# First block of the GNN and MoE kernel: edge-index preparation moved ahead of layer norm, and a two-tile lag for the linear-layer consumers

A Trainium2 kernel in raw Bass, reviewed for correctness before it was run.

## The reference

~~~python
import numpy as np
import jax
import jax.numpy as jnp
def _softmax(x, axis=-1):
    return jax.nn.softmax(x, axis=axis)
def _gelu(x):
    return jax.nn.gelu(x, approximate=True)
def _silu(x):
    return jax.nn.silu(x)
def _sigmoid(x):
    return jax.nn.sigmoid(x)
def _layernorm(x, axis=-1, eps=1e-05):
    m = jnp.mean(x, axis=axis, keepdims=True)
    v = jnp.var(x, axis=axis, keepdims=True)
    return (x - m) / jnp.sqrt(v + eps)
def _scatter_add(tgt, idx, src, axis=0):
    return tgt.at[idx].add(src)
def _segment_sum(src, seg, n):
    return jax.ops.segment_sum(src, seg, n)
kernel_name = 'mk_gnn_ffn_d1_gnn_r8_9b589e'
def setup_inputs(seed: int=0):
    np.random.seed(seed)
    _w = jnp.asarray
    def _rec_inputs():
        import jax
        import jax.numpy as jnp
        _gk = jax.random.key(seed)
        x = -0.000202 + 1 * jax.random.normal(jax.random.fold_in(_gk, 1), (6250, 256), jnp.float32)
        src = jax.random.randint(jax.random.fold_in(_gk, 2), (200000,), 0, 6250, jnp.int32)
        dst = jax.random.randint(jax.random.fold_in(_gk, 3), (200000,), 0, 6250, jnp.int32)
        _o = jnp.argsort(dst, stable=True)
        src = src[_o]
        dst = dst[_o]
        edge_attr_4 = 0.00121237 + 1.00026 * jax.random.normal(jax.random.fold_in(_gk, 12), (200000, 4), jnp.float32)
        edge_attr_8 = jax.random.uniform(jax.random.fold_in(_gk, 13), (200000, 8), jnp.float32, 0.0, 1)
        node_vec1 = jax.random.uniform(jax.random.fold_in(_gk, 14), (6250, 1), jnp.float32, 0.0, 1)
        return (x, src, dst, edge_attr_4, edge_attr_8, node_vec1)
    x, src, dst, edge_attr_4, edge_attr_8, node_vec1 = _rec_inputs()
    def _L0_gnn_setup():
        import jax, jax.numpy as jnp
        import numpy as np
        N = 3125
        E = 50000
        MUL = 64
        NB = 8
        RN = 64
        NUM_NEIGH = 16.0
        INV_SQRT3 = 1.0 / np.sqrt(3.0)
        def _forward(node_input, node_attr, edge_attr, edge_length_embedded, W_sc0, W_sc1, W_lin1_0, W_lin1_1, fc_w0, fc_w1, W_lin2_0, W_lin2_1, edge_src, edge_dst):
            Nn = node_input.shape[0]
            z = node_attr
            x0 = node_input[:, :MUL]
            x1 = node_input[:, MUL:].reshape(Nn, MUL, 3)
            inv_m = 1.0 / np.sqrt(MUL)
            s0 = x0 @ W_sc0 * z * inv_m
            s1 = jnp.einsum('nuc,uv->nvc', x1, W_sc1) * z[:, :, None] * inv_m
            h0 = x0 @ W_lin1_0 * z * inv_m
            h1 = jnp.einsum('nuc,uv->nvc', x1, W_lin1_1) * z[:, :, None] * inv_m
            hid = jax.nn.silu(edge_length_embedded @ fc_w0 / np.sqrt(NB))
            w = hid @ fc_w1 / np.sqrt(RN)
            wA, wB, wC, wD = (w[:, :MUL], w[:, MUL:2 * MUL], w[:, 2 * MUL:3 * MUL], w[:, 3 * MUL:])
            xs0 = h0[edge_src]
            xs1 = h1[edge_src]
            sh0 = edge_attr[:, :1]
            sh1 = edge_attr[:, 1:4]
            midA = wA * xs0 * sh0
            midD = wD * jnp.einsum('euc,ec->eu', xs1, sh1) * INV_SQRT3
            midB = (wB * xs0)[:, :, None] * sh1[:, None, :]
            midC = wC[:, :, None] * xs1 * sh0[:, None, :]
            mid0 = jnp.concatenate([midA, midD], axis=1)
            mid1 = jnp.concatenate([midB, midC], axis=1)
            inv_nb = 1.0 / np.sqrt(NUM_NEIGH)
            y0 = jax.ops.segment_sum(mid0, edge_dst, num_segments=Nn) * inv_nb
            y1 = jax.ops.segment_sum(mid1.reshape(mid1.shape[0], -1), edge_dst, num_segments=Nn).reshape(Nn, 2 * MUL, 3) * inv_nb
            inv_2m = 1.0 / np.sqrt(2 * MUL)
            o0 = y0 @ W_lin2_0 * z * inv_2m
            o1 = jnp.einsum('nuc,uv->nvc', y1, W_lin2_1) * z[:, :, None] * inv_2m
            c_s = np.float32(np.sin(np.pi / 8.0))
            c_x = np.float32(np.cos(np.pi / 8.0))
            out0 = c_s * s0 + c_x * o0
            out1 = c_s * s1 + c_x * o1
            return jnp.concatenate([out0, out1.reshape(Nn, 3 * MUL)], axis=1)
        key = jax.random.key(seed)
        ks = jax.random.split(key, 14)
        f32 = jnp.float32
        return {'node_input': jax.random.normal(ks[0], (N, 4 * MUL), f32), 'node_attr': jnp.ones((N, 1), f32), 'edge_src': jax.random.randint(ks[1], (E,), 0, N, dtype=jnp.int32), 'edge_dst': jax.random.randint(ks[2], (E,), 0, N, dtype=jnp.int32), 'edge_attr': jax.random.normal(ks[3], (E, 4), f32), 'edge_length_embedded': jax.random.uniform(ks[4], (E, NB), f32), 'W_sc0': jax.random.normal(ks[5], (MUL, MUL), f32), 'W_sc1': jax.random.normal(ks[6], (MUL, MUL), f32), 'W_lin1_0': jax.random.normal(ks[7], (MUL, MUL), f32), 'W_lin1_1': jax.random.normal(ks[8], (MUL, MUL), f32), 'fc_w0': jax.random.normal(ks[9], (NB, RN), f32), 'fc_w1': jax.random.normal(ks[10], (RN, 4 * MUL), f32), 'W_lin2_0': jax.random.normal(ks[11], (2 * MUL, MUL), f32), 'W_lin2_1': jax.random.normal(ks[12], (2 * MUL, MUL), f32)}
    _L0_gnn_all = _L0_gnn_setup()
    _L0_gnn_in = {k: v for k, v in _L0_gnn_all.items() if k in ('W_sc0', 'W_sc1', 'W_lin1_0', 'W_lin1_1', 'fc_w0', 'fc_w1', 'W_lin2_0', 'W_lin2_1')}
    del _L0_gnn_all
    def _L0_ffn_setup():
        import jax, jax.numpy as jnp
        import numpy as np
        NUM_EXPERTS = 8
        TOP_K = 2
        B, S, D = (8, 1024, 256)
        def _moe(tokens, router_w, w1, b1, w2, b2):
            N = tokens.shape[0]
            E = router_w.shape[0]
            logits = tokens.astype(jnp.float32) @ router_w.astype(jnp.float32).T
            probs = jax.nn.softmax(logits, axis=-1)
            rw, re = jax.lax.top_k(probs, TOP_K)
            if TOP_K > 1:
                rw = rw / jnp.maximum(rw.sum(-1, keepdims=True), 1e-12)
            rw = rw.astype(tokens.dtype)
            combine = jnp.zeros((N, E), tokens.dtype).at[jnp.arange(N)[:, None], re].set(rw)
            out = tokens
            for e in range(E):
                h = jax.nn.gelu(tokens @ w1[e] + b1[e], approximate=False)
                y = h @ w2[e] + b2[e]
                out = out + combine[:, e:e + 1] * y
            return out
        key = jax.random.key(seed)
        ks = jax.random.split(key, 4)
        scale = 1.0 / np.sqrt(D).astype(np.float32)
        return {'input_embeddings': jax.random.normal(ks[0], (B, S, D), jnp.float32), 'router_w': jax.random.normal(ks[1], (NUM_EXPERTS, D), jnp.float32) * scale, 'w1': jax.random.normal(ks[2], (NUM_EXPERTS, D, D), jnp.float32) * scale, 'b1': jnp.zeros((NUM_EXPERTS, D), jnp.float32), 'w2': jax.random.normal(ks[3], (NUM_EXPERTS, D, D), jnp.float32) * scale, 'b2': jnp.zeros((NUM_EXPERTS, D), jnp.float32)}
    _L0_ffn_all = _L0_ffn_setup()
    _L0_ffn_in = {k: v for k, v in _L0_ffn_all.items() if k in ('router_w', 'w1', 'b1', 'w2', 'b2')}
    del _L0_ffn_all
    return {'x': x, 'src': src, 'dst': dst, 'edge_attr_4': edge_attr_4, 'edge_attr_8': edge_attr_8, 'node_vec1': node_vec1, 'L0_gnn_W_sc0': _L0_gnn_in['W_sc0'], 'L0_gnn_W_sc1': _L0_gnn_in['W_sc1'], 'L0_gnn_W_lin1_0': _L0_gnn_in['W_lin1_0'], 'L0_gnn_W_lin1_1': _L0_gnn_in['W_lin1_1'], 'L0_gnn_fc_w0': _L0_gnn_in['fc_w0'], 'L0_gnn_fc_w1': _L0_gnn_in['fc_w1'], 'L0_gnn_W_lin2_0': _L0_gnn_in['W_lin2_0'], 'L0_gnn_W_lin2_1': _L0_gnn_in['W_lin2_1'], 'L0_ffn_router_w': _L0_ffn_in['router_w'], 'L0_ffn_w1': _L0_ffn_in['w1'], 'L0_ffn_b1': _L0_ffn_in['b1'], 'L0_ffn_w2': _L0_ffn_in['w2'], 'L0_ffn_b2': _L0_ffn_in['b2']}
def reference(x, src, dst, edge_attr_4, edge_attr_8, node_vec1, L0_gnn_W_sc0, L0_gnn_W_sc1, L0_gnn_W_lin1_0, L0_gnn_W_lin1_1, L0_gnn_fc_w0, L0_gnn_fc_w1, L0_gnn_W_lin2_0, L0_gnn_W_lin2_1, L0_ffn_router_w, L0_ffn_w1, L0_ffn_b1, L0_ffn_w2, L0_ffn_b2):
    import jax
    import jax.numpy as jnp
    def _L0_gnn_ref(node_input, node_attr, edge_src, edge_dst, edge_attr, edge_length_embedded, W_sc0, W_sc1, W_lin1_0, W_lin1_1, fc_w0, fc_w1, W_lin2_0, W_lin2_1):
        import jax, jax.numpy as jnp
        import numpy as np
        N = 3125
        E = 50000
        MUL = 64
        NB = 8
        RN = 64
        NUM_NEIGH = 16.0
        INV_SQRT3 = 1.0 / np.sqrt(3.0)
        def _forward(node_input, node_attr, edge_attr, edge_length_embedded, W_sc0, W_sc1, W_lin1_0, W_lin1_1, fc_w0, fc_w1, W_lin2_0, W_lin2_1, edge_src, edge_dst):
            Nn = node_input.shape[0]
            z = node_attr
            x0 = node_input[:, :MUL]
            x1 = node_input[:, MUL:].reshape(Nn, MUL, 3)
            inv_m = 1.0 / np.sqrt(MUL)
            s0 = x0 @ W_sc0 * z * inv_m
            s1 = jnp.einsum('nuc,uv->nvc', x1, W_sc1) * z[:, :, None] * inv_m
            h0 = x0 @ W_lin1_0 * z * inv_m
            h1 = jnp.einsum('nuc,uv->nvc', x1, W_lin1_1) * z[:, :, None] * inv_m
            hid = jax.nn.silu(edge_length_embedded @ fc_w0 / np.sqrt(NB))
            w = hid @ fc_w1 / np.sqrt(RN)
            wA, wB, wC, wD = (w[:, :MUL], w[:, MUL:2 * MUL], w[:, 2 * MUL:3 * MUL], w[:, 3 * MUL:])
            xs0 = h0[edge_src]
            xs1 = h1[edge_src]
            sh0 = edge_attr[:, :1]
            sh1 = edge_attr[:, 1:4]
            midA = wA * xs0 * sh0
            midD = wD * jnp.einsum('euc,ec->eu', xs1, sh1) * INV_SQRT3
            midB = (wB * xs0)[:, :, None] * sh1[:, None, :]
            midC = wC[:, :, None] * xs1 * sh0[:, None, :]
            mid0 = jnp.concatenate([midA, midD], axis=1)
            mid1 = jnp.concatenate([midB, midC], axis=1)
            inv_nb = 1.0 / np.sqrt(NUM_NEIGH)
            y0 = jax.ops.segment_sum(mid0, edge_dst, num_segments=Nn) * inv_nb
            y1 = jax.ops.segment_sum(mid1.reshape(mid1.shape[0], -1), edge_dst, num_segments=Nn).reshape(Nn, 2 * MUL, 3) * inv_nb
            inv_2m = 1.0 / np.sqrt(2 * MUL)
            o0 = y0 @ W_lin2_0 * z * inv_2m
            o1 = jnp.einsum('nuc,uv->nvc', y1, W_lin2_1) * z[:, :, None] * inv_2m
            c_s = np.float32(np.sin(np.pi / 8.0))
            c_x = np.float32(np.cos(np.pi / 8.0))
            out0 = c_s * s0 + c_x * o0
            out1 = c_s * s1 + c_x * o1
            return jnp.concatenate([out0, out1.reshape(Nn, 3 * MUL)], axis=1)
        return _forward(node_input, node_attr, edge_attr, edge_length_embedded, W_sc0, W_sc1, W_lin1_0, W_lin1_1, fc_w0, fc_w1, W_lin2_0, W_lin2_1, edge_src, edge_dst)
    def _L0_ffn_ref(input_embeddings, router_w, w1, b1, w2, b2):
        import jax, jax.numpy as jnp
        import numpy as np
        NUM_EXPERTS = 8
        TOP_K = 2
        B, S, D = (8, 1024, 256)
        def _moe(tokens, router_w, w1, b1, w2, b2):
            N = tokens.shape[0]
            E = router_w.shape[0]
            logits = tokens.astype(jnp.float32) @ router_w.astype(jnp.float32).T
            probs = jax.nn.softmax(logits, axis=-1)
            rw, re = jax.lax.top_k(probs, TOP_K)
            if TOP_K > 1:
                rw = rw / jnp.maximum(rw.sum(-1, keepdims=True), 1e-12)
            rw = rw.astype(tokens.dtype)
            combine = jnp.zeros((N, E), tokens.dtype).at[jnp.arange(N)[:, None], re].set(rw)
            out = tokens
            for e in range(E):
                h = jax.nn.gelu(tokens @ w1[e] + b1[e], approximate=False)
                y = h @ w2[e] + b2[e]
                out = out + combine[:, e:e + 1] * y
            return out
        b, s, d = input_embeddings.shape
        tokens = input_embeddings.reshape(b * s, d)
        return _moe(tokens, router_w, w1, b1, w2, b2).reshape(b, s, d)
    x = x + _L0_gnn_ref(_layernorm(x, axis=-1), node_vec1, src, dst, edge_attr_4, edge_attr_8, L0_gnn_W_sc0, L0_gnn_W_sc1, L0_gnn_W_lin1_0, L0_gnn_W_lin1_1, L0_gnn_fc_w0, L0_gnn_fc_w1, L0_gnn_W_lin2_0, L0_gnn_W_lin2_1)
    x = x + _L0_ffn_ref(_layernorm(x, axis=-1)[None], L0_ffn_router_w, L0_ffn_w1, L0_ffn_b1, L0_ffn_w2, L0_ffn_b2)[0]
    return x
_drawn_inputs = setup_inputs
def setup_inputs(seed=0):
    import zlib
    import numpy as np
    out = dict(_drawn_inputs(seed))
    spreads = {'L0_ffn_b1': (0.0, 0.329), 'L0_ffn_b2': (0.0, 0.1)}
    factors = {}
    for name, (base, spread) in spreads.items():
        noise = np.random.default_rng([zlib.crc32(name.encode()), seed]).standard_normal(out[name].shape)
        drawn = base * np.exp(spread * noise) if base else spread * noise
        out[name] = jnp.asarray(drawn.astype(out[name].dtype))
    for name, factor in factors.items():
        out[name] = (out[name] * factor).astype(out[name].dtype)
    return out
~~~

## The kernel before

This version passed the check below.

Parts that the change does not touch are left out, as marked.

~~~python
from contextlib import ExitStack
import numpy as np
import concourse.bass as bass
from concourse import mybir
F32 = mybir.dt.float32
I32 = mybir.dt.int32
U32 = mybir.dt.uint32
ALU = mybir.AluOpType
ACT = mybir.ActivationFunctionType
AX = mybir.AxisListType
P = 128
N, E = 6250, 200000
MUL, NB, RN = 64, 8, 64
D = 4 * MUL
Y = 2 * D
NT = -(-N // P)
NPAD = NT * P
SUBS, QS = 4, 4
WIN = QS * P
GROUP = SUBS * WIN
GT = SUBS * QS
NG = -(-E // GROUP)
EPAD = NG * GROUP
RANKS = P // SUBS
NE, TOPK = 8, 2
CH = 512
EPS = 1e-5
SKIP = 1.0e6
C_S = float(np.float32(np.sin(np.pi / 8.0)))
C_X = float(np.float32(np.cos(np.pi / 8.0)))
INV_M = 1.0 / np.sqrt(MUL)
OUT_SCALE = float(C_X / np.sqrt(2 * MUL) / np.sqrt(16.0) / np.sqrt(RN))
INV_SQRT3 = float(1.0 / np.sqrt(3.0))
def since(eng, sem, value):
    if not isinstance(value, int) or value > 0:
        eng.wait_ge(sem, value)
def in_pairs(eng, count, body):
    body(0, 0, 0)
    body(1, 1, 0)
    with eng.Fori(1, count // 2) as i:
        body(2 * i, 0, i)
        body(2 * i + 1, 1, i)
# ... lines 43 to 51 left out
def gnn_moe(nc, x, z, src, dst, dst_nat, firsts, sh, e8, w_sc0, w_sc1, w_l10, w_l11, fc0, fc1, w_l20, w_l21,
            router_t, w1, b1, w2, b2, out):
    h_table = nc.dram_tensor("h_table", (NPAD, D), F32, kind="Internal").ap()
    y_sums = nc.dram_tensor("y_sums", (NPAD, Y), F32, kind="Internal").ap()
    comb_rows = nc.dram_tensor("comb_rows", (NE, NPAD), F32, kind="Internal").ap()
    with ExitStack() as whole:
        def sb(name, shape, dt=F32, ctx=whole):
            return ctx.enter_context(nc.sbuf_tensor(name, shape, dt))
        windows = ExitStack()
        X = sb("X", [P, NT, D])
        zcol = sb("zcol", [P, NT])
        ident = sb("ident", [P, P])
        ones = sb("ones", [P, P])
        mean = sb("mean", [P, NT])
        rstd = sb("rstd", [P, NT])
        eps_col = sb("eps_col", [P, 1])
        riota = sb("riota", [P, SUBS, RANKS], ctx=windows)
# ... lines 69 to 72 left out
        rank = sb("rank", [P, NG * GT], ctx=windows)
        dst_i = sb("dst_i", [P, NG * GT], I32, ctx=windows)
        flag = sb("flag", [1, 1], I32, windows)
        def stats_to_rstd(dve, st, tmp, chain, sqrt_in, sqrt_out):
            m1, q1, m2, q2 = st[:, :, 1], st[:, :, 2], st[:, :, 4], st[:, :, 5]
            chain.then(dve.tensor_tensor(mean[:, :], m1, m2, ALU.add))
            chain.then(dve.tensor_tensor(tmp[:, :], m1, m2, ALU.subtract))
            chain.then(dve.tensor_scalar(mean[:, :], mean[:, :], 0.5, None, ALU.mult))
            chain.then(dve.scalar_tensor_tensor(tmp[:, :], tmp[:, :], D / 4.0, tmp[:, :], ALU.mult, ALU.mult))
            chain.then(dve.tensor_tensor(tmp[:, :], tmp[:, :], q1, ALU.add))
            dve.tensor_tensor(tmp[:, :], tmp[:, :], q2, ALU.add).then_inc(sqrt_in, 1)
            dve.wait_ge(sqrt_out, 1)
            chain.then(dve.reciprocal(rstd[:, :], rstd[:, :]))
        with ExitStack() as c1:
            def s1(name, shape, dt=F32):
                return sb(name, shape, dt, c1)
            def sem(name):
                return c1.enter_context(nc.semaphore(name))
            CHUNKS, PER = 7, NT // 7
            st = s1("st", [P, NT, 6])
            tmp = s1("tmp", [P, NT])
            wlin = s1("wlin", [P, 2, 2 * P])
            xn = [s1(f"xn{u}", [P, 4, MUL]) for u in range(2)]
            xnT = [s1(f"xnT{u}", [P, 2 * P]) for u in range(2)]
            hrow = [s1(f"hrow{u}", [P, 2, P]) for u in range(2)]
            z_h = s1("z_h", [P, NT])
            z_s = s1("z_s", [P, NT])
            dst_a = s1("dst_a", [NG, GROUP + 1], I32)
            diff = s1("diff", [NG, GROUP])
            base_i = s1("base_i", [P, 2, SUBS], I32)
            base_f = s1("base_f", [P, 2, SUBS])
            bad = s1("bad", [P, 4])
            diag = s1("diag", [P, NG, SUBS])
            spread = s1("spread", [P, 2, SUBS, RANKS])
            rcol = s1("rcol", [P, 1])
            next_col = s1("next_col", [P, NG])
            bad_f = s1("bad_f", [1, 1])
            tps = [c1.enter_context(nc.psum_tensor(f"tps{u}", [P, 512], F32)) for u in range(2)]
            lin_ps, sc_ps = ([c1.enter_context(nc.psum_tensor(f"{name}{u}", [P, 512], F32)) for u in range(2)] for name in ("lin_ps", "sc_ps"))
            base_ps = c1.enter_context(nc.psum_tensor("base_ps", [P, 512], F32))
            col_ps = c1.enter_context(nc.psum_tensor("col_ps", [P, 512], F32))
            x_in = [sem(f"x_in{c}") for c in range(CHUNKS)]
            w_in, z_in, dst_in = sem("w_in"), sem("z_in"), sem("dst_in")
            w_zero, pool_const = sem("w_zero"), sem("pool_const")
            pool_step = sem("pool_step")
            dve_step, var_ready, std_ready = sem("dve_step"), sem("var_ready"), sem("std_ready")
            const_ready, z_ready = sem("const_ready"), sem("z_ready")
            xn_ready, tr_ready, xnT_ready, lin_ready = sem("xn_ready"), sem("tr_ready"), sem("xnT_ready"), sem("lin_ready")
            h_ready, x_done = sem("h_ready"), sem("x_done")
            h_out = [sem(f"h_out{u}") for u in range(2)]
            spread_ready, spread_ps, bad_ready = sem("spread_ready"), sem("spread_ps"), sem("bad_ready")
            with nc.Block() as block:
                @block.sync
                def _(sp):
                    xt = x.rearrange("(t p) d -> p t d", p=P)
                    for c in range(CHUNKS):
                        sp.dma_start(X[:, c * PER:(c + 1) * PER, :], xt[:, c * PER:(c + 1) * PER, :]).then_inc(x_in[c], 16)
                    def store(t, u, _k):
                        sp.wait_ge(h_ready, t + 1)
                        sp.dma_start(h_table[bass.ds(t * P, P), :], hrow[u][:, :, :].rearrange("p a b -> p (a b)")).then_inc(h_out[u], 16)
                    in_pairs(sp, NT, store)
                    sp.wait_ge(h_out[0], 16 * (NT - NT // 2))
                    sp.wait_ge(h_out[1], 16 * (NT // 2))
                @block.gpsimd
                def _(pool):
                    chain = Chain(pool, pool_step)
                    pool.memset(wlin[:, :, :], 0.0).then_inc(w_zero, 1)
                    chain.then(pool.memset(ident[:, :], 0.0))
                    pool.memset(ones[:, :], 1.0)
                    chain.then(pool.affine_select(out=ident[:, :], in_=ident[:, :], compare_op=ALU.not_equal, fill=1.0,
                                                  base=0, pattern=[[-1, P]], channel_multiplier=1))
                    chain.then(pool.iota(riota[:, :, :], [[0, SUBS], [1, RANKS]], base=0, channel_multiplier=0,
                                         allow_small_or_imprecise_dtypes=True))
                    for j in range(SUBS):
                        chain.then(pool.iota(rcol[j * RANKS:(j + 1) * RANKS, :], [[1, 1]], base=0, channel_multiplier=1,
                                             allow_small_or_imprecise_dtypes=True))
                    pool.sem_inc(pool_const, 1)
                @block.scalar
                def _(act):
                    act.dma_start(zcol[:, :], z).then_inc(z_in, 16)
                    act.wait_ge(w_zero, 1)
                    for b, (top, bottom) in enumerate((((w_l10, w_sc0), (w_l11, w_sc1)), ((w_l11, w_sc1), (w_l11, w_sc1)))):
                        for half, ws in enumerate((top, bottom)):
                            for k, w in enumerate(ws):
                                lo = k * P + half * MUL
                                act.dma_start(wlin[half * MUL:(half + 1) * MUL, b, lo:lo + MUL], w).then_inc(w_in, 16)
                    act.dma_start(dst_a[:, :], bass.AP(dst_nat.tensor, 0, [[GROUP, NG], [1, GROUP + 1]])).then_inc(dst_in, 16)
                    act.dma_start(dst_i[:, :], dst).then_inc(dst_in, 16)
                    act.dma_start(base_i[0:NG, :, :], firsts).then_inc(dst_in, 16)
                    act.wait_ge(const_ready, 1)
                    act.wait_ge(var_ready, 1)
                    act.activation(rstd[:, :], tmp[:, :], ACT.Sqrt, bias=eps_col[:, 0:1], scale=1.0 / D).then_inc(std_ready, 1)
                    def h_of(t, u, k):
                        act.wait_ge(lin_ready, t + 1)
                        since(act, h_out[u], 16 * k)
                        act.activation(hrow[u][:, :, :], lin_ps[u][:, 0:2 * P].rearrange("p (a b) -> p a b", a=2), ACT.Copy,
                                       scale=z_h[:, bass.ds(t, 1)]).then_inc(h_ready, 1)
                    def body(t, u, k):
                        act.wait_ge(tr_ready, t + 1)
                        since(act, lin_ready, t - 1)
                        act.copy(xnT[u][:, :], tps[u][:, 0:2 * P]).then_inc(xnT_ready, 1)
                        if not isinstance(t, int) or t > 0:
                            h_of(t - 1, 1 - u, k - 1 + u)
                    act.wait_ge(z_ready, 2)
                    in_pairs(act, NT, body)
                    h_of(NT - 1, 0, NT // 2)
                @block.tensor
                def _(pe):
                    pe.wait_ge(pool_const, 1)
                    pe.wait_ge(w_in, 16 * 8)
                    def lin(t, u):
                        pe.wait_ge(xnT_ready, t + 1)
                        since(pe, h_ready, t - 1)
                        since(pe, x_done, t - 1)
                        for k, to in enumerate((lin_ps, sc_ps)):
                            for b in range(2):
                                last = pe.matmul(to[u][:, b * P:(b + 1) * P], xnT[u][:, b * P:(b + 1) * P], wlin[:, b, k * P:(k + 1) * P],
                                                 start=True, stop=True)
                        last.then_inc(lin_ready, 1)
                    def body(t, u, k):
                        pe.wait_ge(xn_ready, t + 1)
                        since(pe, xnT_ready, t - 1)
                        for b in range(2):
                            last = pe.transpose(tps[u][:, b * P:(b + 1) * P], xn[u][:, 2 * b:2 * b + 2, :], ident[:, :])
                        last.then_inc(tr_ready, 1)
                        if not isinstance(t, int) or t > 0:
                            lin(t - 1, 1 - u)
                    in_pairs(pe, NT, body)
                    lin(NT - 1, 0)
                    pe.wait_ge(spread_ready, 1)
                    pe.matmul(base_ps[:, 0:NG * SUBS], ones[:, :], diag[:, :, :], start=True, stop=True)
                    for k in range(2):
                        pe.matmul(col_ps[:, k * P:k * P + NG], spread[:, k, :, :], ident[:, 0:NG],
                                  start=True, stop=True)
                    pe.wait_ge(bad_ready, 1)
                    pe.matmul(base_ps[0:1, 511:512], bad[:, 2:3], ones[:, 0:1], start=True, stop=True).then_inc(spread_ps, 1)
                @block.vector
                def _(dve):
                    chain = Chain(dve, dve_step)
                    dve.memset(eps_col[:, :], EPS).then_inc(const_ready, 1)
                    dve.wait_ge(z_in, 16)
                    dve.tensor_scalar(z_h[:, :], zcol[:, :], INV_M, None, ALU.mult).then_inc(z_ready, 1)
                    dve.tensor_scalar(z_s[:, :], zcol[:, :], INV_M * C_S, None, ALU.mult).then_inc(z_ready, 1)
                    for c in range(CHUNKS):
                        dve.wait_ge(x_in[c], 16)
                        with dve.Fori(c * PER, (c + 1) * PER) as t:
                            dve.bn_stats(st[:, bass.ds(t, 1), :].rearrange("p a b -> p (a b)"),
                                         X[:, bass.ds(t, 1), :].rearrange("p a b -> p (a b)"))
                    chain.then(dve.memset(bad[:, :], 0.0))
                    stats_to_rstd(dve, st, tmp, chain, var_ready, std_ready)
                    def residual(t, u):
                        dve.wait_ge(lin_ready, t + 1)
                        xt = X[:, bass.ds(t, 1), :].rearrange("p a b -> p (a b)")
                        x0, x1 = xt[:, 0:MUL], xt[:, MUL:D].rearrange("p (v c) -> p c v", c=3)
                        s = sc_ps[u][:, 0:D].rearrange("p (c v) -> p c v", c=4)
                        dve.scalar_tensor_tensor(x0, s[:, 0, :], z_s[:, bass.ds(t, 1)], x0, ALU.mult, ALU.add)
                        dve.scalar_tensor_tensor(x1, s[:, 1:4, :], z_s[:, bass.ds(t, 1)], x1,
                                                 ALU.mult, ALU.add).then_inc(x_done, 1)
                    def body(t, u, k):
                        since(dve, tr_ready, t - 1)
                        xt = X[:, bass.ds(t, 1), :].rearrange("p a b -> p (a b)")
                        m, r = mean[:, bass.ds(t, 1)], rstd[:, bass.ds(t, 1)]
                        dve.tensor_scalar(xn[u][:, 0, :], xt[:, 0:MUL], m, r, ALU.subtract, ALU.mult)
                        dve.tensor_scalar(xn[u][:, 1:4, :], xt[:, MUL:D].rearrange("p (v c) -> p c v", c=3), m, r,
                                          ALU.subtract, ALU.mult).then_inc(xn_ready, 1)
                        if not isinstance(t, int) or t > 0:
                            residual(t - 1, 1 - u)
                    in_pairs(dve, NT, body)
                    residual(NT - 1, 0)
                    dve.wait_ge(dst_in, 16 * 3)
                    chain.then(dve.memset(base_f[:, :, :], 0.0))
                    chain.then(dve.tensor_copy(base_f[0:NG, :, :], base_i[0:NG, :, :]))
                    chain.then(dve.memset(base_f[0:1, 0, 0:1], 0.0))
                    chain.then(dve.tensor_tensor(diff[:, :], dst_a[:, 1:GROUP + 1], dst_a[:, 0:GROUP], ALU.subtract))
                    chain.then(dve.tensor_reduce(bad[0:NG, 0:1], diff[:, :], AX.X, ALU.min))
                    chain.then(dve.tensor_tensor(diff[:, 0:SUBS], base_f[0:NG, 1, :], base_f[0:NG, 0, :], ALU.subtract))
                    chain.then(dve.tensor_reduce(bad[0:NG, 1:2], diff[:, 0:SUBS], AX.X, ALU.max))
                    chain.then(dve.tensor_scalar(bad[:, 0:1], bad[:, 0:1], 0.0, None, ALU.is_lt))
                    chain.then(dve.tensor_scalar(bad[:, 1:2], bad[:, 1:2], float(RANKS - 1), None, ALU.is_gt))
                    dve.tensor_tensor(bad[:, 2:3], bad[:, 0:1], bad[:, 1:2], ALU.add).then_inc(bad_ready, 1)
                    dve.wait_ge(pool_const, 1)
                    dve.tensor_tensor(diag[:, :, :], ident[:, 0:NG, None].to_broadcast((P, NG, SUBS)),
                                      base_f[:, 0:1, :].to_broadcast((P, NG, SUBS)), ALU.mult)
                    for k in range(2):
                        last = dve.tensor_copy(spread[:, k, :, :], base_f[:, k, :, None].to_broadcast((P, SUBS, RANKS)))
                    last.then_inc(spread_ready, 1)
                    dve.wait_ge(spread_ps, 1)
                    chain.then(dve.tensor_scalar(neg_base[:, :, :].rearrange("p g j -> p (g j)"), base_ps[:, 0:NG * SUBS], -1.0, None, ALU.mult))
                    chain.then(dve.tensor_scalar(ncol[:, :], col_ps[:, 0:NG], rcol[:, 0:1], None, ALU.add))
                    chain.then(dve.tensor_scalar(neg_ncol[:, :], ncol[:, :], -1.0, None, ALU.mult))
                    chain.then(dve.tensor_tensor(next_col[:, :], ncol[:, :], col_ps[:, P:P + NG], ALU.is_ge))
                    chain.then(dve.scalar_tensor_tensor(row_index[:, :], next_col[:, :], SKIP, ncol[:, :], ALU.mult, ALU.add))
                    chain.then(dve.tensor_tensor(rank[:, :].rearrange("p (w q) -> p w q", q=QS), dst_i[:, :].rearrange("p (w q) -> p w q", q=QS),
                                                 neg_base[:, :, :].rearrange("p g j -> p (g j)")[:, :, None].to_broadcast((P, NG * SUBS, QS)), ALU.add))
                    chain.then(dve.tensor_scalar(flag[:, :], base_ps[0:1, 511:512], 0.0, None, ALU.is_gt))
        with ExitStack() as c2:
            def s2(name, shape, dt=F32):
                return sb(name, shape, dt, c2)
            def sem(name):
                return c2.enter_context(nc.semaphore(name))
            fc0_s = s2("fc0_s", [P, P])
            fc1_s = s2("fc1_s", [P, 2, D])
            e8_s = [s2(f"e8_s{v}", [P, 2, WIN]) for v in range(2)]
            src_s = [s2(f"src_s{v}", [P, GT], I32) for v in range(2)]
            sh_s = [s2(f"sh_s{v}", [P, GT, 4]) for v in range(2)]
            hid = [[s2(f"hid{v}{h}", [P, WIN]) for h in range(2)] for v in range(2)]
            xs = [s2(f"xs{v}", [P, QS, SUBS, D]) for v in range(2)]
            mid = [s2(f"mid{k}", [P, SUBS, Y]) for k in range(4)]
            eq = s2("eq", [P, GT, RANKS])
            sel = [s2(f"sel{v}", [P, GT, 4, RANKS]) for v in range(2)]
            same = [s2(f"same{v}", [P, SUBS, RANKS]) for v in range(2)]
            carry = [s2(f"carry{v}", [P, RANKS]) for v in range(2)]
            part = [s2(f"part{v}", [P, Y]) for v in range(2)]
            total = [s2(f"total{v}", [P, Y]) for v in range(2)]
            row_s = [s2(f"row_s{v}", [P, 1], U32) for v in range(2)]
            before = s2("before", [P, P])
            first = s2("first", [P, 2])
            w_ps = [[c2.enter_context(nc.psum_tensor(f"w_ps{k}{h}", [P, 2, D], F32)) for h in range(2)] for k in range(2)]
            y_ps = [c2.enter_context(nc.psum_tensor(f"y_ps{v}", [P, Y], F32)) for v in range(2)]
            hid_ps = c2.enter_context(nc.psum_tensor("hid_ps", [P, WIN], F32))
            t_ps = c2.enter_context(nc.psum_tensor("t_ps", [P, Y], F32))
# ... lines 294 to 306 left out
            def products(dve, w, x_row, m):
                wk = w.rearrange("p (f k u) -> p f k u", f=2, k=2)
                mk = m.rearrange("p (b u) -> p b u", u=MUL)
                dve.tensor_tensor(mk[:, 0:8:7, :], wk[:, 0, :, :], x_row[:, None, 0:MUL].to_broadcast((P, 2, MUL)), ALU.mult)
                return dve.tensor_tensor(mk[:, 1:7, :].rearrange("p (k c) u -> p k c u", k=2), wk[:, 1, :, None, :].to_broadcast((P, 2, 3, MUL)),
                                         x_row[:, MUL:D].rearrange("p (c u) -> p c u", c=3)[:, None, :, :].to_broadcast((P, 2, 3, MUL)), ALU.mult)
            def segment(pe, acc, lhs, m, first):
                to = acc.rearrange("p (b u) -> p b u", u=MUL)
                yield lambda: pe.matmul(to[:, 0:8:2, :], lhs(0), m[:, 0:D], start=first, stop=False, skip_group_check=True)
                for c in range(1, 4):
                    moving = m[:, D:Y].rearrange("p (b u) -> p b u", u=MUL)[:, c - 1:4:4 - c, :]
                    yield lambda c=c, moving=moving: pe.matmul(to[:, 1:2 * c + 2:2 * c, :], lhs(c), moving, start=False, stop=False, skip_group_check=True)
            with nc.Block() as block:
                @block.sync
                def _(sp):
                    sp.wait_ge(fc_zero, 4)
                    for h in range(2):
                        sp.dma_start(fc0_s[h * NB:(h + 1) * NB, h * RN:(h + 1) * RN], fc0).then_inc(fc_in, 16)
                        sp.dma_start(fc1_s[h * RN:(h + 1) * RN, h, :], fc1).then_inc(fc_in, 16)
                    bad = sp.value_load(flag[0:1, 0:1], min_val=0, max_val=1)
                    with sp.If(bad == 0):
                        def load(g, v, k):
                            if k is not None:
                                sp.wait_ge(hid_done, 2 * (g - 1))
                            sp.dma_start(e8_s[v][0:2 * NB, :, :], e8[bass.ds(g, 1), :, :, :].rearrange("g h f e -> f (g h) e")).then_inc(e8_in[v], 16)
                            if k is not None:
                                for q in range(QS):
                                    sp.wait_ge(xs_in[v][q], 16 * SUBS * k)
                            sp.dma_start(src_s[v][:, :], src[bass.ds(g, 1), :, :].rearrange("g p t -> (g p) t")).then_inc(src_in[v], 16)
                            if k is not None:
                                sp.wait_ge(sel_done, g - 1)
                            sp.dma_start(sh_s[v][:, :, :].rearrange("p t c -> p (t c)"), sh[bass.ds(g, 1), :, :].rearrange("g p t -> (g p) t")).then_inc(sh_in[v], 16)
                        load(0, 0, None)
                        load(1, 1, None)
                        with sp.Fori(1, NG // 2) as i:
                            load(2 * i, 0, i)
                            load(2 * i + 1, 1, i)
                    with sp.Else():
                        sp.wait_ge(g_zero, 1)
                        with sp.Fori(0, NT) as t:
                            sp.dma_start(y_sums[bass.ds(t * P, P), :], total[0][:, :]).then_inc(g_cleared, 16)
                        sp.wait_ge(g_cleared, 16 * NT)
                        with sp.Fori(0, NG) as g:
                            for j in range(SUBS):
                                for q in range(QS):
# ... lines 352 to 447 left out
                def _(pe):
                    pe.wait_ge(fc_in, 16 * 4)
                    bad = pe.value_load(flag[0:1, 0:1], min_val=0, max_val=1)
                    with pe.If(bad == 0):
                        def first_layer(g, v, k, h):
                            pe.wait_ge(e8_in[v], 16 * (k + 1))
                            since(pe, hid_ready, 2 * g + h)
                            pe.matmul(hid_ps[:, :], fc0_s[:, :], e8_s[v][:, h, :], start=True, stop=True).then_inc(hid_done, 1)
                        def second_layer(g, v, q):
                            if q == 0:
# ... lines 458 to 473 left out
                        def hand_over(g, v):
                            since(pe, part_done, g)
                            since(pe, same_done, g)
                            pe.matmul(y_ps[v][0:RANKS, :], carry[1 - v][:, :], part[1 - v][:, :], start=False, stop=True,
                                      skip_group_check=True).then_inc(y_done, 1)
                        def merge(g, v):
                            pe.wait_ge(part_done, g + 1)
                            pe.wait_ge(same_done, g + 1)
                            since(pe, total_done, 2 * g)
                            pe.matmul(t_ps[:, :], same[v][:, :, :], part[v][:, :], start=True, stop=True).then_inc(t_done, 1)
                        def body(g, v, k, last=False):
                            started = not isinstance(g, int) or g > 0
# ... lines 486 to 509 left out
                    with pe.Else():
                        with pe.Fori(0, NG * GT) as s:
                            pe.wait_ge(g_in, 16 * (s + 1))
                            pe.matmul(hid_ps[:, 0:P], fc0_s[:, :], e8_s[0][:, 0, 0:P], start=True, stop=True).then_inc(g_hid, 1)
                            pe.wait_ge(g_silu, s + 1)
                            pe.matmul(w_ps[0][0][:, :, :], hid[0][0][:, 0:P], fc1_s[:, :, :], start=True, stop=True).then_inc(g_w, 1)
                            pe.wait_ge(g_sel, 3 * s + 1)
                            pe.transpose(t_ps[:, 0:P], same[0][:, :, :], ident[:, :]).then_inc(g_sum, 1)
                            pe.wait_ge(g_sel, 3 * s + 3)
                            parts = list(segment(pe, y_ps[0][:, :], lambda c: sel[0][:, c, :, :].rearrange("p a r -> p (a r)"), mid[0][:, 0, :], True))
# ... lines 520 to 523 left out
                def _(dve):
# ... lines 525 to 534 left out
                    with dve.If(bad == 0):
                        def select(g, v, k):
# ... lines 537 to 541 left out
                            dve.tensor_tensor(sel[v][:, :, :, :], eq[:, :, None, :].to_broadcast((P, GT, 4, RANKS)),
                                              sh_s[v][:, :, :, None].to_broadcast((P, GT, 4, RANKS)), ALU.mult).then_inc(sel_done, 1)
                        def share(g, v, last):
                            since(dve, t_done, g - 1)
# ... lines 546 to 549 left out
                            dve.scalar_tensor_tensor(same[v][:, :, :], riota[:, :, :], neg_ncol[:, bass.ds(g, 1)],
                                                     neg_base[:, bass.ds(g, 1), :].rearrange("p g j -> p (g j)")[:, :, None].to_broadcast((P, SUBS, RANKS)),
                                                     ALU.add, ALU.is_equal).then_inc(same_done, 1)
                        def messages(g, v, k, q):
                            dve.wait_ge(w_done, 4 * g + q + 1)
# ... lines 555 to 572 left out
                    with dve.Else():
                        with dve.Fori(0, NG * GT) as s:
# ... lines 575 to 579 left out
                            step(1, dve.tensor_scalar(dst_col, dst_i[:, bass.ds(s, 1)], 1.0, None, ALU.mult))
                            dve.tensor_scalar(same[0][:, :, :].rearrange("p j r -> p (j r)"), dst_col.to_broadcast((P, P)), 1.0, None, ALU.mult).then_inc(g_sel, 1)
                            dve.tensor_scalar(row_s[0][:, :], dst_col, 1.0, None, ALU.mult).then_inc(g_row, 1)
                            dve.wait_ge(g_sum, 2 * s + 1)
                            eqm = eq[:, 0:4, :].rearrange("p a b -> p (a b)")
# ... lines 585 to 597 left out
                            dve.wait_ge(g_old, 16 * (s + 1))
                            dve.tensor_tensor(total[0][:, :], total[1][:, :], y_ps[0][:, :], ALU.add).then_inc(g_new, 1)
        windows.close()
        with ExitStack() as c3:
            def s3(name, shape, dt=F32):
                return sb(name, shape, dt, c3)
            def sem(name):
                return c3.enter_context(nc.semaphore(name))
# ... lines 606 to 620 left out
            with nc.Block() as block, ExitStack() as c:
# ... lines 622 to 631 left out
                tps = [c.enter_context(nc.psum_tensor(f"ytp{u}", [P, Y], F32)) for u in range(2)]
                ops = [c.enter_context(nc.psum_tensor(f"yop{u}", [P, 512], F32)) for u in range(2)]
                logit_ps = c.enter_context(nc.psum_tensor("logit_ps", [P, 512], F32))
                ct_ps = c.enter_context(nc.psum_tensor("ct_ps", [P, 512], F32))
                LW = -(-NT // 16)
                @block.sync
                def _(sp):
                    def load(t, u, k):
                        since(sp, tr_done, t - 1)
                        sp.dma_start(yb[u][:, :], y_sums[bass.ds(t * P, P), :]).then_inc(x_in[u], 16)
                    in_pairs(sp, NT, load)
                    for e in range(NE):
# ... lines 644 to 655 left out
                def _(pool):
                    pool.iota(eighth[:, :], [[-1, NE]], base=NE, channel_multiplier=0, allow_small_or_imprecise_dtypes=True).then_inc(pool_ready, 1)
                    def body(t, u, k):
                        pool.wait_ge(tn_done, t + 1)
# ... lines 660 to 665 left out
                def _(act):
                    act.dma_start(wl2[:, 0, :], w_l20).then_inc(wl_in, 16)
                    for h in range(2):
                        act.dma_start(wl2[(1 - h) * MUL:(2 - h) * MUL, 1, :], w_l21[h * MUL:(h + 1) * MUL, :]).then_inc(wl_in, 16)
                    act.dma_start(router_s[:, :, :], router_t.rearrange("(k p) e -> p k e", p=P)).then_inc(wl_in, 16)
                    act.wait_ge(wl_in, 64)
# ... lines 672 to 678 left out
                    in_pairs(act, NT, take)
                    act.wait_ge(var_ready, 1)
                    act.activation(rstd[:, :], tmp[:, :], ACT.Sqrt, bias=eps_col[:, 0:1], scale=1.0 / D).then_inc(std_ready, 1)
                    def keep(t, u, k):
                        act.wait_ge(tp_done, t + 1)
# ... lines 684 to 692 left out
                def _(pe):
# ... lines 694 to 701 left out
                    def turn(t, u, k):
                        pe.wait_ge(x_in[u], 16 * (k + 1))
                        since(pe, tr_taken, t - 1)
                        for b in range(4):
# ... lines 706 to 734 left out
                def _(dve):
                    chain = Chain(dve, dve_step)
                    dve.memset(b2_s[:, :], 0.0).then_inc(b2_zero, 1)
                    dve.memset(ct_ps[:, :], 0.0)
                    def residual(t, u, k):
                        dve.wait_ge(o_done, t + 1)
                        xt = X[:, bass.ds(t, 1), :].rearrange("p a b -> p (a b)")
                        dve.scalar_tensor_tensor(xt, ops[u][:, 0:D], zcol[:, bass.ds(t, 1)], xt, ALU.mult, ALU.add).then_inc(o_taken, 1)
                        if not isinstance(t, int) or t > 0:
                            stats(t - 1)
# ... lines 745 to 751 left out
                    def norm(t, u, k):
                        since(dve, tp_done, t - 1)
                        since(dve, kept, t - 1)
                        xt = X[:, bass.ds(t, 1), :].rearrange("p a b -> p (a b)")
                        dve.tensor_scalar(tn[u][:, :], xt, mean[:, bass.ds(t, 1)], rstd[:, bass.ds(t, 1)], ALU.subtract, ALU.mult).then_inc(tn_done, 1)
                    in_pairs(dve, NT, norm)
                    def wide(col):
# ... lines 759 to 762 left out
                    chain.then(dve.tensor_reduce(top[0][:, :], logit, AX.X, ALU.max))
                    dve.tensor_tensor(rest[:, :, :], logit, wide(top[0]), ALU.subtract).then_inc(shifted, 1)
                    dve.wait_ge(powered, 1)
                    chain.then(dve.tensor_reduce(top[0][:, :], prob[:, :, :], AX.X, ALU.add))
# ... lines 767 to 784 left out
                    chain.then(dve.tensor_tensor(pick[0][:, :, :], pick[0][:, :, :], prob[:, :, :], ALU.mult))
                    dve.tensor_tensor(comb[:, :, :], pick[0][:, :, :], wide(top[2]), ALU.mult).then_inc(comb_done, 1)
            with nc.Block() as block, ExitStack() as c:
                cbc = [sb(f"cbc{u}", [P, NE, CH], F32, c) for u in range(2)]
# ... lines 789 to 792 left out
                hps = [c.enter_context(nc.psum_tensor(f"hps{m}", [P, CH], F32)) for m in range(4)]
                acc = [c.enter_context(nc.psum_tensor(f"acc{d}", [P, CH], F32)) for d in range(2)]
                fps = [c.enter_context(nc.psum_tensor(f"fps{n}", [P, 2, D], F32)) for n in range(2)]
                def esem(name):
                    return c.enter_context(nc.semaphore(name))
# ... lines 798 to 801 left out
                FULL = NPAD // CH
                LASTW = NPAD - FULL * CH
                U = 2 * NE
# ... lines 805 to 816 left out
                def _(pool):
                    def store(n, u, k, w):
                        pool.wait_ge(x_done, n + 1)
                        pool.dma_start(out.rearrange("(t p) d -> p t d", p=P)[:, bass.ds(n * (CH // P), w // P), :],
                                       X[:, bass.ds(n * (CH // P), w // P), :]).then_inc(out_in, 16)
# ... lines 822 to 887 left out
                def _(dve):
# ... lines 889 to 891 left out
                    def body(n, u, k, w):
                        dve.wait_ge(c_in[u], 32 * (k + 1))
                        for e in range(NE):
                            for m in range(2):
# ... lines 896 to 898 left out
                                since(dve, e_done, i - 3)
                                dve.tensor_tensor(gs[s][:, 0:w], g_s[s][:, 0:w], cbc[u][:, e, 0:w], ALU.mult).then_inc(gs_done, 1)
                            if e == 4 and (not isinstance(n, int) or n > 0):
                                add(n - 1, CH)
                    def add(n, w):
                        dve.wait_ge(f_done, n + 1)
                        for h in range(-(-w // (2 * P))):
                            tiles = min(2, w // P - 2 * h)
                            xt = X[:, bass.ds(n * (CH // P) + 2 * h, tiles), :]
                            last = dve.tensor_tensor(xt, fps[h][:, 0:tiles, :], xt, ALU.add)
                        last.then_inc(x_done, 1)
                    chunks(dve, body)
                    add(FULL, LASTW)
def kernel(x, src, dst, edge_attr_4, edge_attr_8, node_vec1, L0_gnn_W_sc0, L0_gnn_W_sc1, L0_gnn_W_lin1_0,
# ... lines 913 to 944 left out
    aps = {k: nc.dram_tensor(f"in_{k}", a.shape, mybir.dt.from_np(a.dtype), kind="ExternalInput").ap() for k, a in arrays.items()}
    out = nc.dram_tensor("out_0", (NPAD, D), F32, kind="ExternalOutput").ap()
# ... lines 947 to 950 left out
~~~

## The change

The change shortens the first block by doing the edge-index work (window bases, ranks, row indices, sortedness flag) while the node features are still loading. The three index loads go to the front of the sync queue, and the matching matmuls and vector work move ahead of the statistics. The scalar and vector engines now consume each tile's linear outputs two tiles late instead of one, so they wait less on the tensor engine. The statistics loop is unrolled in Python to drop the runtime loop cost.

~~~diff
--- before.py
+++ after.py
@@ -123,8 +123,11 @@
             spread_ready, spread_ps, bad_ready = sem("spread_ready"), sem("spread_ps"), sem("bad_ready")
             with nc.Block() as block:
                 @block.sync
                 def _(sp):
+                    sp.dma_start(dst_a[:, :], bass.AP(dst_nat.tensor, 0, [[GROUP, NG], [1, GROUP + 1]])).then_inc(dst_in, 16)
+                    sp.dma_start(dst_i[:, :], dst).then_inc(dst_in, 16)
+                    sp.dma_start(base_i[0:NG, :, :], firsts).then_inc(dst_in, 16)
                     xt = x.rearrange("(t p) d -> p t d", p=P)
                     for c in range(CHUNKS):
                         sp.dma_start(X[:, c * PER:(c + 1) * PER, :], xt[:, c * PER:(c + 1) * PER, :]).then_inc(x_in[c], 16)
                     def store(t, u, _k):
@@ -155,11 +158,8 @@
                         for half, ws in enumerate((top, bottom)):
                             for k, w in enumerate(ws):
                                 lo = k * P + half * MUL
                                 act.dma_start(wlin[half * MUL:(half + 1) * MUL, b, lo:lo + MUL], w).then_inc(w_in, 16)
-                    act.dma_start(dst_a[:, :], bass.AP(dst_nat.tensor, 0, [[GROUP, NG], [1, GROUP + 1]])).then_inc(dst_in, 16)
-                    act.dma_start(dst_i[:, :], dst).then_inc(dst_in, 16)
-                    act.dma_start(base_i[0:NG, :, :], firsts).then_inc(dst_in, 16)
                     act.wait_ge(const_ready, 1)
                     act.wait_ge(var_ready, 1)
                     act.activation(rstd[:, :], tmp[:, :], ACT.Sqrt, bias=eps_col[:, 0:1], scale=1.0 / D).then_inc(std_ready, 1)
                     def h_of(t, u, k):
@@ -170,16 +170,24 @@
                     def body(t, u, k):
                         act.wait_ge(tr_ready, t + 1)
                         since(act, lin_ready, t - 1)
                         act.copy(xnT[u][:, :], tps[u][:, 0:2 * P]).then_inc(xnT_ready, 1)
-                        if not isinstance(t, int) or t > 0:
-                            h_of(t - 1, 1 - u, k - 1 + u)
+                        if not isinstance(t, int) or t > 1:
+                            h_of(t - 2, u, k - 1)
                     act.wait_ge(z_ready, 2)
                     in_pairs(act, NT, body)
+                    h_of(NT - 2, 1, NT // 2 - 1)
                     h_of(NT - 1, 0, NT // 2)
                 @block.tensor
                 def _(pe):
                     pe.wait_ge(pool_const, 1)
+                    pe.wait_ge(spread_ready, 1)
+                    pe.matmul(base_ps[:, 0:NG * SUBS], ones[:, :], diag[:, :, :], start=True, stop=True)
+                    for k in range(2):
+                        pe.matmul(col_ps[:, k * P:k * P + NG], spread[:, k, :, :], ident[:, 0:NG],
+                                  start=True, stop=True)
+                    pe.wait_ge(bad_ready, 1)
+                    pe.matmul(base_ps[0:1, 511:512], bad[:, 2:3], ones[:, 0:1], start=True, stop=True).then_inc(spread_ps, 1)
                     pe.wait_ge(w_in, 16 * 8)
                     def lin(t, u):
                         pe.wait_ge(xnT_ready, t + 1)
                         since(pe, h_ready, t - 1)
@@ -198,48 +206,16 @@
                         if not isinstance(t, int) or t > 0:
                             lin(t - 1, 1 - u)
                     in_pairs(pe, NT, body)
                     lin(NT - 1, 0)
-                    pe.wait_ge(spread_ready, 1)
-                    pe.matmul(base_ps[:, 0:NG * SUBS], ones[:, :], diag[:, :, :], start=True, stop=True)
-                    for k in range(2):
-                        pe.matmul(col_ps[:, k * P:k * P + NG], spread[:, k, :, :], ident[:, 0:NG],
-                                  start=True, stop=True)
-                    pe.wait_ge(bad_ready, 1)
-                    pe.matmul(base_ps[0:1, 511:512], bad[:, 2:3], ones[:, 0:1], start=True, stop=True).then_inc(spread_ps, 1)
                 @block.vector
                 def _(dve):
                     chain = Chain(dve, dve_step)
                     dve.memset(eps_col[:, :], EPS).then_inc(const_ready, 1)
                     dve.wait_ge(z_in, 16)
                     dve.tensor_scalar(z_h[:, :], zcol[:, :], INV_M, None, ALU.mult).then_inc(z_ready, 1)
                     dve.tensor_scalar(z_s[:, :], zcol[:, :], INV_M * C_S, None, ALU.mult).then_inc(z_ready, 1)
-                    for c in range(CHUNKS):
-                        dve.wait_ge(x_in[c], 16)
-                        with dve.Fori(c * PER, (c + 1) * PER) as t:
-                            dve.bn_stats(st[:, bass.ds(t, 1), :].rearrange("p a b -> p (a b)"),
-                                         X[:, bass.ds(t, 1), :].rearrange("p a b -> p (a b)"))
                     chain.then(dve.memset(bad[:, :], 0.0))
-                    stats_to_rstd(dve, st, tmp, chain, var_ready, std_ready)
-                    def residual(t, u):
-                        dve.wait_ge(lin_ready, t + 1)
-                        xt = X[:, bass.ds(t, 1), :].rearrange("p a b -> p (a b)")
-                        x0, x1 = xt[:, 0:MUL], xt[:, MUL:D].rearrange("p (v c) -> p c v", c=3)
-                        s = sc_ps[u][:, 0:D].rearrange("p (c v) -> p c v", c=4)
-                        dve.scalar_tensor_tensor(x0, s[:, 0, :], z_s[:, bass.ds(t, 1)], x0, ALU.mult, ALU.add)
-                        dve.scalar_tensor_tensor(x1, s[:, 1:4, :], z_s[:, bass.ds(t, 1)], x1,
-                                                 ALU.mult, ALU.add).then_inc(x_done, 1)
-                    def body(t, u, k):
-                        since(dve, tr_ready, t - 1)
-                        xt = X[:, bass.ds(t, 1), :].rearrange("p a b -> p (a b)")
-                        m, r = mean[:, bass.ds(t, 1)], rstd[:, bass.ds(t, 1)]
-                        dve.tensor_scalar(xn[u][:, 0, :], xt[:, 0:MUL], m, r, ALU.subtract, ALU.mult)
-                        dve.tensor_scalar(xn[u][:, 1:4, :], xt[:, MUL:D].rearrange("p (v c) -> p c v", c=3), m, r,
-                                          ALU.subtract, ALU.mult).then_inc(xn_ready, 1)
-                        if not isinstance(t, int) or t > 0:
-                            residual(t - 1, 1 - u)
-                    in_pairs(dve, NT, body)
-                    residual(NT - 1, 0)
                     dve.wait_ge(dst_in, 16 * 3)
                     chain.then(dve.memset(base_f[:, :, :], 0.0))
                     chain.then(dve.tensor_copy(base_f[0:NG, :, :], base_i[0:NG, :, :]))
                     chain.then(dve.memset(base_f[0:1, 0, 0:1], 0.0))
@@ -264,8 +240,33 @@
                     chain.then(dve.scalar_tensor_tensor(row_index[:, :], next_col[:, :], SKIP, ncol[:, :], ALU.mult, ALU.add))
                     chain.then(dve.tensor_tensor(rank[:, :].rearrange("p (w q) -> p w q", q=QS), dst_i[:, :].rearrange("p (w q) -> p w q", q=QS),
                                                  neg_base[:, :, :].rearrange("p g j -> p (g j)")[:, :, None].to_broadcast((P, NG * SUBS, QS)), ALU.add))
                     chain.then(dve.tensor_scalar(flag[:, :], base_ps[0:1, 511:512], 0.0, None, ALU.is_gt))
+                    for c in range(CHUNKS):
+                        dve.wait_ge(x_in[c], 16)
+                        for t in range(c * PER, (c + 1) * PER):
+                            dve.bn_stats(st[:, t, :], X[:, t, :])
+                    stats_to_rstd(dve, st, tmp, chain, var_ready, std_ready)
+                    def residual(t, u):
+                        dve.wait_ge(lin_ready, t + 1)
+                        xt = X[:, bass.ds(t, 1), :].rearrange("p a b -> p (a b)")
+                        x0, x1 = xt[:, 0:MUL], xt[:, MUL:D].rearrange("p (v c) -> p c v", c=3)
+                        s = sc_ps[u][:, 0:D].rearrange("p (c v) -> p c v", c=4)
+                        dve.scalar_tensor_tensor(x0, s[:, 0, :], z_s[:, bass.ds(t, 1)], x0, ALU.mult, ALU.add)
+                        dve.scalar_tensor_tensor(x1, s[:, 1:4, :], z_s[:, bass.ds(t, 1)], x1,
+                                                 ALU.mult, ALU.add).then_inc(x_done, 1)
+                    def body(t, u, k):
+                        since(dve, tr_ready, t - 1)
+                        xt = X[:, bass.ds(t, 1), :].rearrange("p a b -> p (a b)")
+                        m, r = mean[:, bass.ds(t, 1)], rstd[:, bass.ds(t, 1)]
+                        dve.tensor_scalar(xn[u][:, 0, :], xt[:, 0:MUL], m, r, ALU.subtract, ALU.mult)
+                        dve.tensor_scalar(xn[u][:, 1:4, :], xt[:, MUL:D].rearrange("p (v c) -> p c v", c=3), m, r,
+                                          ALU.subtract, ALU.mult).then_inc(xn_ready, 1)
+                        if not isinstance(t, int) or t > 1:
+                            residual(t - 2, u)
+                    in_pairs(dve, NT, body)
+                    residual(NT - 2, 1)
+                    residual(NT - 1, 0)
         with ExitStack() as c2:
             def s2(name, shape, dt=F32):
                 return sb(name, shape, dt, c2)
             def sem(name):
~~~

## The check

The check is the build for the chip, then a run in the instruction-level simulator with its race detector on. The run must end, and the outputs must be finite and agree with the reference within bounds. The ways it can end:

A. it passes
B. a data race: two accesses to the same memory (SBUF, PSUM or DRAM) that nothing orders, a PSUM bank conflict among them
C. a semaphore race: a wait that different increments can meet, or an increment or clear that is not ordered with a wait and can change what the wait sees
D. deadlock or hang: instructions wait on each other for ever, whether the build finds the cycle, the simulator stops, or the run times out
E. NaN or inf turns up in an output or on the way
F. wrong values: finite, but they differ from the reference by more than the check allows
G. a read of memory that was never written or still holds another tile's data, or an access out of bounds
H. the build refuses the kernel: no space, an operand or instruction that the hardware rules do not allow, or a check of the builder such as low-precision accumulation
I. the chip stops the program with an error

## The review, before the run

Sizes: NT = 49, NG = 98, CHUNKS × PER = 7 × 7. `in_pairs` is taken to end with body(48, 0, 24).

**Two-tile lag, scalar engine.** `h_of(t - 2, u, k - 1)` keeps t = 2k + u consistent. The wait `16 * k` inside `h_of` then covers the k earlier stores from `hrow[u]`. At t = 48 it runs h_of(46, 0, 23). The tail runs h_of(47, 1, 23) and h_of(48, 0, 24). That is 49 increments of `h_ready`, matching the 49 stores. Safe.

**Two-tile lag, vector engine.** Residuals 0 to 46 run in the loop, and 47 and 48 in the tail. `x_done` reaches 49. Safe.

**Deadlock in the pipeline.** `lin(t-1)`, inside tensor body t, needs `h_ready` ≥ t-2 and `x_done` ≥ t-2. Those come from h_of(t-3) and residual(t-3), both in body t-1 of their engines. These in turn need lin(t-3), from tensor body t-2. The last lin(48) needs counts of 47, supplied by body 48. No cycle.

**PSUM and ping-pong buffers.**
- The eight banks are separate.
- `tps[u]` is guarded by `xnT_ready` ≥ t-1.
- `lin_ps` and `sc_ps` are guarded by `h_ready` and `x_done` ≥ t-1.
- `xnT[u]` is guarded by `lin_ready` ≥ t-1, and `xn[u]` by `tr_ready` ≥ t-1.

All hold with the longer lag.

**Moved index section.**
- `dst_in` still gets three DMAs, and the vector engine waits for the full 48.
- The tensor engine waits for `pool_const`, `spread_ready` and `bad_ready` before the matmuls that read those operands.
- The vector engine waits for `spread_ps` before reading `base_ps` and `col_ps`.
- None of this depends on `w_in`, `var_ready` or the tile loop, so the earlier position cannot hang.
- `bad` is cleared with a chained memset before its columns are filled.
- The matmul groups keep their old order in their banks.

**Shapes.** `st[:, t, :]` is [128, 6] and `X[:, t, :]` is [128, 256], the same operands as the rearranged slices. Arithmetic is unchanged.

**Statistics to rstd: least trust.** `chain.then(ins)` receives an instruction that has already been emitted, so its wait can only come after that instruction. It orders later readers, not the instruction's own inputs.

The old sequence was: `bn_stats` loop, `chain.then(dve.memset(bad[:, :], 0.0))`, `stats_to_rstd`. `bn_stats` carries no increment. The chained memset, being later in the same in-order queue, was the completion wait for all 49 `bn_stats` writes before `st` was read.

In the new sequence that memset sits before `dve.wait_ge(dst_in, 16 * 3)`. The last `dve.bn_stats(st[:, t, :], X[:, t, :])`, t = 48, is followed directly by `chain.then(dve.tensor_tensor(mean[:, :], m1, m2, ALU.add))`. Here `m1` is `st[:, :, 1]` and `m2` is `st[:, :, 4]`, both including row 48. No semaphore wait and no other instruction stands between write and read. The `dve.wait_ge(x_in[c], 16)` waits concern only loads, and the chained `flag` write comes before the statistics.

The Trainium skill's "VectorE: DVE Perf Modes" says a same-engine read-after-write is not made safe by program order or the pipeline drain, and needs a semaphore. The visible dependent vector steps respect this: each op in `stats_to_rstd` is chained to the next, and so is each `base_f`, `diff` and `bad` step. The read of `st` is now the exception. A race detector that tracks engine completion should report it on `st`, in the first block. Computed values would probably still look right in an in-order simulation.

The fix is a completion increment on the last `bn_stats` and a wait on it before `stats_to_rstd`.

The remaining doubt is whether the detector accepts same-engine order. The dense chaining suggests it does not.

Chances: A 10%, B 84%, C 1%, D 2%, E 0.5%, F 1%, G 0.5%, H 1%, I 0%.

Forecast: B

## The result

The version failed with a data race.

~~~text
RaceCondition: Single-core race (core 0)
READ(st) without proper synchronization with prior op WRITE(st) which is DVE instruction #25, but this READ is only synchronized with DVE instructions through #24.
Prior Instruction I-319 : DVE BNStats wait:S[x_in0]>=16 out=[dt.float32@st_set:[[294, 128], [1, 6]]] in=[dt.float32@X_set:[[12544, 128], [1, 256]]] 
Current Instruction I-374 : DVE TensorTensor out=[dt.float32@mean_set:[[49, 128], [1, 49]]] in=[dt.float32@st_set+1:[[294, 128], [6, 49]], dt.float32@st_set+4:[[294, 128], [6, 49]]] op=AluOpType.add  update:S[dve_step]++1
~~~

## The repair

A later version passed the same check. Against the failing version:

~~~diff
--- before.py
+++ after.py
@@ -238,19 +238,20 @@
                     chain.then(dve.tensor_scalar(neg_ncol[:, :], ncol[:, :], -1.0, None, ALU.mult))
                     chain.then(dve.tensor_tensor(next_col[:, :], ncol[:, :], col_ps[:, P:P + NG], ALU.is_ge))
                     chain.then(dve.scalar_tensor_tensor(row_index[:, :], next_col[:, :], SKIP, ncol[:, :], ALU.mult, ALU.add))
                     chain.then(dve.tensor_tensor(rank[:, :].rearrange("p (w q) -> p w q", q=QS), dst_i[:, :].rearrange("p (w q) -> p w q", q=QS),
                                                  neg_base[:, :, :].rearrange("p g j -> p (g j)")[:, :, None].to_broadcast((P, NG * SUBS, QS)), ALU.add))
                     chain.then(dve.tensor_scalar(flag[:, :], base_ps[0:1, 511:512], 0.0, None, ALU.is_gt))
                     for c in range(CHUNKS):
                         dve.wait_ge(x_in[c], 16)
                         for t in range(c * PER, (c + 1) * PER):
-                            dve.bn_stats(st[:, t, :], X[:, t, :])
+                            last = dve.bn_stats(st[:, t, :], X[:, t, :])
+                    chain.then(last)
                     stats_to_rstd(dve, st, tmp, chain, var_ready, std_ready)
                     def residual(t, u):
                         dve.wait_ge(lin_ready, t + 1)
                         xt = X[:, bass.ds(t, 1), :].rearrange("p a b -> p (a b)")
                         x0, x1 = xt[:, 0:MUL], xt[:, MUL:D].rearrange("p (v c) -> p c v", c=3)
                         s = sc_ps[u][:, 0:D].rearrange("p (c v) -> p c v", c=4)
                         dve.scalar_tensor_tensor(x0, s[:, 0, :], z_s[:, bass.ds(t, 1)], x0, ALU.mult, ALU.add)
                         dve.scalar_tensor_tensor(x1, s[:, 1:4, :], z_s[:, bass.ds(t, 1)], x1,
                                                  ALU.mult, ALU.add).then_inc(x_done, 1)
~~~

## Why

The fault is a missing completion wait between the statistics and the first instruction that reads them, both on the vector engine.

In the version before, the order was the `bn_stats` loop, then `chain.then(dve.memset(bad[:, :], 0.0))`, then `stats_to_rstd(...)`. The memset has nothing to do with `st`. But it was chained, it was issued on the same engine after every `bn_stats`, and its wait came before the first read of `st`. The `bn_stats` instructions carry no increment of their own, so that memset is what visibly covered them. The version passed.

The change moved the memset to the top of the vector stream and put the statistics after the whole index section. The last chained instruction before the statistics is now `chain.then(dve.tensor_scalar(flag[:, :], ...))`. After it come 49 calls of `dve.bn_stats(st[:, t, :], X[:, t, :])`, none chained, and then `chain.then(dve.tensor_tensor(mean[:, :], m1, m2, ALU.add))`, which reads columns 1 and 4 of all 49 rows. `chain.then` takes an instruction already emitted, so it protects what follows that instruction. The tool shows this: the current instruction has `update:S[dve_step]++1` and no wait.

The tool's numbers can be counted from the code, leaving out waits:

- 1 to 4: the `eps_col` memset, `z_h`, `z_s`, the `bad` memset.
- 5 to 14: from the first `base_f` memset to the add into `bad[:, 2:3]`.
- 15 to 17: `diag` and the two `spread` copies.
- 18 to 24: `neg_base`, `ncol`, `neg_ncol`, `next_col`, `row_index`, `rank`, `flag`.

Number 24 is therefore `flag`, the last instruction the engine waited for, and number 25 is the first `bn_stats`, trip t = 0. The message agrees: that instruction waits on `S[x_in0]`, and its output and input start at the beginning of `st` and `X`. From the code, all 49 writes were equally uncovered; the report names the earliest. The waits on `x_in[c]` cannot help, because they count loads.

The repair keeps the result in `last = dve.bn_stats(...)` and adds `chain.then(last)` before `stats_to_rstd`. The final `bn_stats` now increments the chain's semaphore, and the engine waits for it before `mean` is computed. The vector queue is in order, so one wait on the last write covers the other 48, as the memset's wait used to. This is a cure and does not merely silence the check: the reader waits for completion of the producer itself.

Nothing else differs between the failing and the passing version. The index loads on the sync queue, the earlier matmuls, the two-tile lag in `h_of` and `residual`, and the unrolled statistics loop are all in the version that passed, so none of them is at fault.

Some things stay open. The body of `Chain` is among the lines left out, so its behaviour is inferred from its use and the tool text. No run shows whether the old runtime loop's back edge would have satisfied the detector without the memset. No run shows whether the failing version's values would have been right.

## On a chip

It could do harm: the Trainium skill's "VectorE: DVE Perf Modes" reports stale same-engine reads measured on trn2 when no semaphore stands between two consecutive vector instructions, and says one intervening instruction removes the effect. By that, the last `bn_stats` (t = 48) is the one most likely exposed, to the `mean` read and not to the `tmp` step, which comes after a chained wait; a stale value there would spoil the normalisation of the last tile. This exact access pattern was not measured and no chip run is shown.

## The review in hindsight

The review was right in letter and place. The deciding step was to ask what had ordered `st` before the change. It observed that "`bn_stats` carries no increment" and that the chained memset "was the completion wait for all 49 `bn_stats` writes", then followed that memset to its new position. Reading `chain.then(ins)` as a wait placed after its argument closed the remaining escape, and the tool's current instruction, which has an update and no wait, bears this out. The review's suggested fix is in substance the one that passed.

One difference of detail, not an error: it worked the case for the last trip, t = 48, while the tool reported the first, t = 0. For the detector all 49 writes were uncovered. The emphasis on the adjacent pair fits the chip better than the check.

## What to carry to other kernels

When an instruction is moved within one engine's stream, check what its completion wait covered besides its own result: an unrelated chained memset may be the only thing that closes a run of unchained writes. For each read on the same engine, find the last instruction known to be complete and compare it with the last write of that buffer; the tool's "through #24" against "#25" is the same comparison, made for the earliest of the uncovered writes. For a run of compute instructions on one in-order engine, put the increment and wait on the last producer itself, so that the ordering does not depend on a neighbour that can be moved away; DMAs are not in general ordered this way.
